# Edge-pass gather semaphores split by group and scoped to the pass, and the node MLP tail re-pipelined with a three-step lag

A Trainium2 kernel in raw Bass, reviewed for correctness before it was run.

## The reference

~~~python
import numpy as np
import jax
import jax.numpy as jnp
def _softmax(x, axis=-1):
    return jax.nn.softmax(x, axis=axis)
def _gelu(x):
    return jax.nn.gelu(x, approximate=True)
def _silu(x):
    return jax.nn.silu(x)
def _sigmoid(x):
    return jax.nn.sigmoid(x)
def _layernorm(x, axis=-1, eps=1e-05):
    m = jnp.mean(x, axis=axis, keepdims=True)
    v = jnp.var(x, axis=axis, keepdims=True)
    return (x - m) / jnp.sqrt(v + eps)
def _scatter_add(tgt, idx, src, axis=0):
    return tgt.at[idx].add(src)
def _segment_sum(src, seg, n):
    return jax.ops.segment_sum(src, seg, n)
kernel_name = 'mk_gnn_preln_d1_gnn_r8_e717e5'
def setup_inputs(seed: int=0):
    np.random.seed(seed)
    _w = jnp.asarray
    def _rec_inputs():
        import jax
        import jax.numpy as jnp
        _gk = jax.random.key(seed)
        x = -0.0003713 + 1 * jax.random.normal(jax.random.fold_in(_gk, 1), (6250, 128), jnp.float32)
        _s = jax.random.randint(jax.random.fold_in(_gk, 2), (100000,), 0, 6250, jnp.int32)
        _d = jax.random.randint(jax.random.fold_in(_gk, 3), (100000,), 0, 6250, jnp.int32)
        _loop = jnp.arange(6250, dtype=jnp.int32)
        src = jnp.concatenate([_s, _d, _loop])
        dst = jnp.concatenate([_d, _s, _loop])
        _o = jnp.argsort(dst, stable=True)
        src = src[_o]
        dst = dst[_o]
        edge_attr_64 = 0.000155561 + 1.00019 * jax.random.normal(jax.random.fold_in(_gk, 11), (206250, 64), jnp.float32)
        return (x, src, dst, edge_attr_64)
    x, src, dst, edge_attr_64 = _rec_inputs()
    def _L0_gnn_setup():
        import jax, jax.numpy as jnp
        import numpy as np
        N, E, D, ED = (12500, 75000, 128, 64)
        RMS_EPS = 1.1920929e-07
        DEG_POWER = 0.5
        key = jax.random.key(seed)
        ks = jax.random.split(key, 12)
        s = 0.05
        return {'x': jax.random.normal(ks[0], (N, D), jnp.float32), 'edge_index': jax.random.randint(ks[1], (2, E), 0, N, jnp.int32), 'edge_attr': jax.random.normal(ks[2], (E, ED), jnp.float32), 'W1n': jax.random.normal(ks[3], (D, D), jnp.float32) * s, 'b1n': jnp.zeros((D,), jnp.float32), 'W2n': jax.random.normal(ks[4], (D, D), jnp.float32) * s, 'b2n': jnp.zeros((D,), jnp.float32), 'W1e': jax.random.normal(ks[5], (ED, D), jnp.float32) * s, 'b1e': jnp.zeros((D,), jnp.float32), 'W2e': jax.random.normal(ks[6], (D, D), jnp.float32) * s, 'b2e': jnp.zeros((D,), jnp.float32), 'gin_eps': jnp.float32(0.0), 'rms_w': jnp.ones((D,), jnp.float32)}
    _L0_gnn_all = _L0_gnn_setup()
    _L0_gnn_in = {k: v for k, v in _L0_gnn_all.items() if k in ('W1n', 'b1n', 'W2n', 'b2n', 'W1e', 'b1e', 'W2e', 'b2e', 'gin_eps', 'rms_w')}
    del _L0_gnn_all
    return {'x': x, 'src': src, 'dst': dst, 'edge_attr_64': edge_attr_64, 'L0_gnn_W1n': _L0_gnn_in['W1n'], 'L0_gnn_b1n': _L0_gnn_in['b1n'], 'L0_gnn_W2n': _L0_gnn_in['W2n'], 'L0_gnn_b2n': _L0_gnn_in['b2n'], 'L0_gnn_W1e': _L0_gnn_in['W1e'], 'L0_gnn_b1e': _L0_gnn_in['b1e'], 'L0_gnn_W2e': _L0_gnn_in['W2e'], 'L0_gnn_b2e': _L0_gnn_in['b2e'], 'L0_gnn_gin_eps': _L0_gnn_in['gin_eps'], 'L0_gnn_rms_w': _L0_gnn_in['rms_w']}
def reference(x, src, dst, edge_attr_64, L0_gnn_W1n, L0_gnn_b1n, L0_gnn_W2n, L0_gnn_b2n, L0_gnn_W1e, L0_gnn_b1e, L0_gnn_W2e, L0_gnn_b2e, L0_gnn_gin_eps, L0_gnn_rms_w):
    import jax
    import jax.numpy as jnp
    def _L0_gnn_ref(x, edge_index, edge_attr, W1n, b1n, W2n, b2n, W1e, b1e, W2e, b2e, gin_eps, rms_w):
        import jax, jax.numpy as jnp
        import numpy as np
        N, E, D, ED = (12500, 75000, 128, 64)
        RMS_EPS = 1.1920929e-07
        DEG_POWER = 0.5
        src, dst = (edge_index[0], edge_index[1])
        n = x.shape[0]
        deg = jnp.maximum(jnp.zeros((n,), x.dtype).at[dst].add(1.0), 1.0)
        edge_weight = (deg[src] * deg[dst]) ** (-DEG_POWER)
        edge_msg = jax.nn.relu(edge_attr @ W1e + b1e) @ W2e + b2e
        messages = (x[src] + edge_msg) * edge_weight[:, None]
        agg = jax.ops.segment_sum(messages, dst, num_segments=n)
        combined = (1.0 + gin_eps) * x + agg
        h = jax.nn.relu(combined @ W1n + b1n) @ W2n + b2n
        out = h + x
        out = out * jax.lax.rsqrt(jnp.mean(out * out, axis=-1, keepdims=True) + RMS_EPS) * rms_w
        return out
    edge_index = jnp.stack([src, dst])
    h = jnp.maximum(_layernorm(x, axis=-1), 0.0)
    x = x + _L0_gnn_ref(h, edge_index, edge_attr_64, L0_gnn_W1n, L0_gnn_b1n, L0_gnn_W2n, L0_gnn_b2n, L0_gnn_W1e, L0_gnn_b1e, L0_gnn_W2e, L0_gnn_b2e, L0_gnn_gin_eps, L0_gnn_rms_w)
    return x
_drawn_inputs = setup_inputs
def setup_inputs(seed=0):
    import zlib
    import numpy as np
    out = dict(_drawn_inputs(seed))
    spreads = {'L0_gnn_b1n': (0.0, 1.396),
     'L0_gnn_b2n': (0.0, 0.606),
     'L0_gnn_b1e': (0.0, 2.0),
     'L0_gnn_b2e': (0.0, 2.0),
     'L0_gnn_rms_w': (1.0, 0.2)}
    factors = {'edge_attr_64': 8.0, 'L0_gnn_W1e': 8.0, 'L0_gnn_W2e': 3.995}
    for name, (base, spread) in spreads.items():
        noise = np.random.default_rng([zlib.crc32(name.encode()), seed]).standard_normal(out[name].shape)
        drawn = base * np.exp(spread * noise) if base else spread * noise
        out[name] = jnp.asarray(drawn.astype(out[name].dtype))
    for name, factor in factors.items():
        out[name] = (out[name] * factor).astype(out[name].dtype)
    return out
~~~

## The kernel before

This version passed the check below.

Parts that the change does not touch are left out, as marked.

~~~python
import concourse.bass as bass
from concourse import mybir
from contextlib import ExitStack
F32 = mybir.dt.float32
BF16 = mybir.dt.bfloat16
I32 = mybir.dt.int32
ALU = mybir.AluOpType
ACT = mybir.ActivationFunctionType
AX = mybir.AxisListType
N, E, D, ED = 6250, 206250, 128, 64
NB = 128
NBLK = -(-N // NB)
FULL = N // NB
REST = N - FULL * NB
T = 16
GT = 8
GP = GT // 2
NG = T // GT
CH = 128 * T
NC = -(-E // CH)
LAST = NC - 1
TAIL0 = E - CH
TWICE = LAST * CH - TAIL0
WIN = 128
NWIN = -(-N // WIN)
NCP = NC + NC % 2
LOW = 32
HIGH = WIN // LOW
NH = -(-N // LOW)
QT = T // 4
ROW = 1 + D
XW = ROW + D
ACCW = QT * LOW * NCP // 2
MASKED = -4096.0
EPS_LN = 1e-5
EPS_RMS = 1.1920929e-07
def build(nc, t):
    ctx = ExitStack()
    with ctx:
        def sb(name, shape, dt=F32):
            return ctx.enter_context(nc.sbuf_tensor(name, shape, dt))
        def sem(name, scope=ctx):
            return scope.enter_context(nc.semaphore(name))
        table = nc.dram_tensor("node_rows", (N, ROW), F32).ap()
# ... lines 45 to 81 left out
        bank = [ctx.enter_context(nc.psum_tensor(f"bank{i}", [128, 512], F32)) for i in range(8)]
# ... lines 83 to 115 left out
        with ExitStack() as st:
            (x_in, dst_in, w_in, bias_in, consts, dve, x_padded, summed_x, mean_ready, summed_sq, rstd_ready,
             std_ready, normed, h_done, found, total_ready, base_ready, base_ps, offset_ready, offset_ps,
             offset_copied, masked, b1n_ps, parts_ready, windows_done) = split_sems(
                "x_in dst_in w_in bias_in consts dve_step x_padded summed_x mean_ready summed_sq rstd_ready "
                "std_ready normed h_done found total_ready base_ready base_ps offset_ready offset_ps "
                "offset_copied masked b1n_ps parts_ready windows_done", st)
            block = st.enter_context(nc.Block())
            @block.sync
            def _(sp):
                sp.dma_start(dst_i[0:LAST, :], t["dst"][0:LAST * CH].rearrange("(c e) -> c e", e=CH)).then_inc(dst_in, 16)
                sp.dma_start(dst_i[LAST:NC, :], t["dst"][TAIL0:E].unsqueeze(0)).then_inc(dst_in, 16)
                for to, of in [
                    (w1e[0:ED, :], t["W1e"]), (w1e[ED:2 * ED, :], t["W1e"]), (w2e[:, :], t["W2e"]),
                    (w1n[:, :], t["W1n"]), (w2n[:, :], t["W2n"]), (b1n[:, :], t["b1n"].rearrange("o d -> d o")),
                    (b2e_col[:, :], t["b2e"].rearrange("o d -> d o")), (b2e_b[:, :], t["b2e"].broadcast_to((128, D))),
                    (rmsw_b[:, :], t["rms_w"].broadcast_to((128, D))), (eps1[:, :], t["eps"].broadcast_to((128, 1))),
                    (parts_f[:, 0, 0, :].rearrange("o (g d) -> o g d", d=D), t["b1e"].unsqueeze(1).broadcast_to((1, GP, D))),
                    (parts_f[:, 1, 0, :].rearrange("o (g d) -> o g d", d=D), t["b2n"].unsqueeze(1).broadcast_to((1, GP, D))),
                ]:
                    sp.dma_start(to, of).then_inc(w_in, 16)
                sp.wait_ge(parts_ready, 1)
                for b in range(2):
                    sp.dma_start(bias_split[:, b, :], parts[:, b, :, :]).then_inc(bias_in, 16)
                sp.wait_ge(bias_in, 32)
            @block.scalar
            def _(act):
                act.wait_ge(x_padded, 1)
                act.dma_start(x_sb[:, 0:FULL, :], t["x"][0:FULL * NB, :].rearrange("(k p) d -> p k d", p=NB)).then_inc(x_in, 16)
                act.dma_start(x_sb[0:REST, FULL, :], t["x"][FULL * NB:N, :]).then_inc(x_in, 16)
                act.wait_ge(x_in, 32)
                for k in range(NBLK):
                    ins = nc.scalar.activation(rows[:, k, 1:ROW], x_sb[:, k, :], ACT.Copy, accum_out=stat[:, 0, k:k + 1])
                ins.then_inc(summed_x, 1)
                act.wait_ge(mean_ready, 1)
                for k in range(NBLK):
                    ins = nc.scalar.activation(rows[:, k, 1:ROW], x_sb[:, k, :], ACT.Square, bias=stat[:, 1, k:k + 1],
                                               accum_out=stat[:, 2, k:k + 1])
                ins.then_inc(summed_sq, 1)
                act.wait_ge(rstd_ready, 1)
                nc.scalar.activation(stat[:, 2, :], stat[:, 2, :], ACT.Sqrt).then_inc(std_ready, 1)
                act.wait_ge(rstd_ready, 2)
                for k in range(NBLK):
                    ins = nc.scalar.activation(rows[:, k, 1:ROW], x_sb[:, k, :], ACT.Relu, bias=stat[:, 4, k:k + 1],
                                               scale=stat[:, 3, k:k + 1])
                ins.then_inc(normed, 1)
            @block.gpsimd
            def _(pool):
                nc.gpsimd.memset(ones[:, :], 1.0).then_inc(consts, 1)
                nc.gpsimd.iota(iota[:, :], pattern=[[1, WIN]], base=0, channel_multiplier=0,
                               allow_small_or_imprecise_dtypes=True).then_inc(consts, 1)
                nc.gpsimd.iota(iota_rep, pattern=[[1, LOW], [0, NCP]], base=0, channel_multiplier=0,
                               allow_small_or_imprecise_dtypes=True).then_inc(consts, 1)
                nc.gpsimd.iota(where_iota[:, :], pattern=[[LOW, NH + HIGH - 1]], base=-LOW * (HIGH - 1),
                               channel_multiplier=0, allow_small_or_imprecise_dtypes=True).then_inc(consts, 1)
                pool.wait_ge(consts, 4)
                nc.gpsimd.affine_select(out=ident[:, :], in_=ones[:, :], compare_op=ALU.is_equal, fill=0.0, base=0,
                                        pattern=[[-1, 128]], channel_multiplier=1).then_inc(consts, 1)
                pool.wait_ge(offset_copied, 1)
                nc.gpsimd.affine_select(out=rel[:, :, LAST], in_=rel[:, :, LAST], compare_op=ALU.is_ge,
                                        fill=MASKED, base=-TWICE, pattern=[[1, T]],
                                        channel_multiplier=T).then_inc(masked, 1)
                pool.wait_ge(normed, 1)
                pool.wait_ge(w_in, 192)
                nc.gpsimd.tensor_tensor(rows[:, :, 1:ROW], rows[:, :, 1:ROW],
                                        b2e_b[:, :].unsqueeze(1).broadcast_to((128, NBLK, D)), ALU.add).then_inc(h_done, 1)
            @block.tensor
            def _(pe):
                pe.wait_ge(consts, 5)
                pe.wait_ge(found, 1)
                for j in range(2):
                    mm = nc.tensor.matmul(bank[4][:, 0:1], ones[0:NC, :], outside[:, j:j + 1], start=j == 0, stop=j == 1)
                mm.then_inc(total_ready, 1)
                pe.wait_ge(base_ready, 1)
                nc.tensor.transpose(bank[5][0:1, 0:NC], base_c[:, :], ident[0:NC, 0:NC]).then_inc(base_ps, 1)
                pe.wait_ge(offset_ready, 1)
                for j in range(T):
                    mm = nc.tensor.transpose(bank[j // 4][:, j % 4 * NCP:j % 4 * NCP + NC], rel_c[:, j:CH:T], ident[0:NC, 0:NC])
                mm.then_inc(offset_ps, 1)
                pe.wait_ge(w_in, 192)
                nc.tensor.matmul(bank[6][:, 0:1], w1n[:, :], b2e_col[:, :], start=True, stop=True).then_inc(b1n_ps, 1)
            @block.vector
            def _(v):
# ... lines 199 to 227 left out
                for j in range(4):
                    ins = nc.vector.tensor_copy(rel[:, 4 * j:4 * j + 4, 0:NC],
                                                bank[j][:, 0:4 * NCP].rearrange("p (t c) -> p t c", t=4)[:, :, 0:NC])
                ins.then_inc(offset_copied, 1)
                v.wait_ge(consts, 5)
                nc.vector.tensor_tensor(fold[:, :], ident[:, 0:LOW], ident[:, LOW:2 * LOW], ALU.add).then_inc(dve, 1)
                n[0] += 1
                v.wait_ge(dve, n[0])
# ... lines 236 to 250 left out
                v.wait_ge(summed_x, 1)
                nc.vector.tensor_scalar(stat[:, 1, :], stat[:, 0, :], -1.0 / D, None, ALU.mult).then_inc(mean_ready, 1)
                v.wait_ge(summed_sq, 1)
                nc.vector.tensor_scalar(stat[:, 2, :], stat[:, 2, :], 1.0 / D, EPS_LN, ALU.mult, ALU.add).then_inc(rstd_ready, 1)
                v.wait_ge(std_ready, 1)
                step(nc.vector.reciprocal(stat[:, 3, :], stat[:, 2, :]))
                nc.vector.tensor_tensor(stat[:, 4, :], stat[:, 1, :], stat[:, 3, :], ALU.mult).then_inc(rstd_ready, 1)
                v.wait_ge(masked, 1)
        n_pass = nc.values_load(npass_i[0:1, 0:1], min_val=1, max_val=NWIN)
# ... lines 260 to 262 left out
        with ExitStack() as st:
# ... lines 264 to 266 left out
            def _(v):
                nc.vector.tensor_scalar(deg[:, :], deg[:, :], 1.0, None, ALU.max).then_inc(clipped, 1)
                v.wait_ge(root_ready, 1)
                nc.vector.reciprocal(deg[:, :], deg[:, :]).then_inc(dve, 1)
                v.wait_ge(dve, 1)
                for q in range(NB // LOW):
                    cols = deg[:, q:NH:NB // LOW]
                    nc.vector.tensor_copy(rows[q * LOW:(q + 1) * LOW, :, 0:1], cols.unsqueeze(2)).then_inc(spread, 1)
                nc.vector.tensor_scalar(npass_f[:, :], npass_f[:, :], float(WIN), None, ALU.mult).then_inc(dve, 1)
                v.wait_ge(dve, 2)
                nc.vector.tensor_scalar(rel[:, :, :], rel[:, :, :], npass_f[:, 0:1], None, ALU.add)
                nc.vector.memset(acc[:, :], 0.0)
            @block.scalar
            def _(act):
                act.wait_ge(clipped, 1)
                nc.scalar.activation(deg[:, :], deg[:, :], ACT.Sqrt).then_inc(root_ready, 1)
            @block.sync
            def _(sp):
                sp.wait_ge(spread, NB // LOW)
                sp.dma_start(table[0:FULL * NB, :].rearrange("(k p) w -> p k w", p=NB), rows[:, 0:FULL, :]).then_inc(stored, 16)
                sp.dma_start(table[FULL * NB:N, :], rows[0:REST, FULL, :]).then_inc(stored, 16)
                sp.wait_ge(stored, 32)
        gathered = [sem(f"gathered{u}") for u in range(2)]
        with nc.Fori(0, n_pass) as p:
            edge_pass(nc, p, t, table, rel, base_f, base_i, a_sb, idx, aT, edge_rows, onehot, iota, w1e, bias_split,
                      ones_bf, w2e, ident, win_sb, rT_sb, acc, bank, gathered)
        with ExitStack() as st:
            (staged, turned, scaled, combined, combT_ps, combT_ready, hidden_ps, hidden_ready, mlp_ps, out_ready,
             squared, ms_ready, rms_ready, inverse, normed, y_ready, stored) = split_sems(
                "staged turned scaled_sums combined combT_ps combT_ready hidden_ps hidden_ready mlp_ps out_ready "
                "squared ms_ready rms_ready inverse normed_out y_ready stored_out", st)
            block = st.enter_context(nc.Block())
            G = 4
            GROUPS = -(-NBLK // G)
            def pair():
                ap = scratch(2 * G * NB)
                return ap.rearrange("p (u g n) -> p u g n", u=2, g=G)
            o2[0] = 0
            stage, comb, combT, hidT, squares = pair(), pair(), pair(), pair(), pair()
            turned_b, combT_b, hidden_b, mlp_b = [[bank[2 * i + u][:, :].rearrange("p (g n) -> p g n", g=G) for u in range(2)]
                                                  for i in range(4)]
            norm = sb("norm", [128, 3, 2, G])
            def blocks(s):
                return NBLK - s * G if s is GROUPS - 1 else G
            def cols(s):
                return bass.ds(s * G, blocks(s))
            def groups(eng, one):
                one(0, 0, True, False, False)
                one(1, 1, True, True, False)
                with eng.Fori(1, (GROUPS - 1) // 2) as i:
                    for u in range(2):
                        one(2 * i + u, u, True, True, True)
                one(GROUPS - 1, 0, True, True, True)
                one(GROUPS, 1, False, True, True)
                one(GROUPS + 1, 0, False, False, True)
            @block.scalar
            def _(act):
                def one(s, u, now, before, earlier):
                    if now:
                        n = blocks(s)
                        nc.scalar.activation(stage[:, u, 0:n, :].rearrange("p g n -> p (g n)"), acc[:, bass.ds(s * (G * NB), n * NB)],
                                             ACT.Copy).then_inc(staged, 1)
                    if before:
                        p = GROUPS - 1 if s is GROUPS else s - 1
                        act.wait_ge(out_ready, p + 1)
                        for g in range(blocks(p)):
                            blk = bass.ds(p * G + g, 1)
                            ins = nc.scalar.activation(squares[:, 1 - u, g, :], rows[:, blk, 1:ROW].rearrange("p o d -> p (o d)"),
                                                       ACT.Square, accum_out=norm[:, 0, 1 - u, g:g + 1])
                        ins.then_inc(squared, 1)
                    if now:
                        act.wait_ge(combT_ps, s + 1)
                        nc.scalar.activation(combT[:, u, 0:n, :], combT_b[u][:, 0:n, :], ACT.Copy).then_inc(combT_ready, 1)
                        act.wait_ge(hidden_ps, s + 1)
                        nc.scalar.activation(hidT[:, u, 0:n, :], hidden_b[u][:, 0:n, :], ACT.Relu,
                                             bias=b1n[:, 0:1]).then_inc(hidden_ready, 1)
                    if before:
                        act.wait_ge(ms_ready, p + 1)
                        nc.scalar.activation(norm[:, 1, 1 - u, 0:blocks(p)], norm[:, 1, 1 - u, 0:blocks(p)], ACT.Sqrt).then_inc(rms_ready, 1)
                groups(act, one)
            @block.tensor
            def _(pe):
                def one(s, u, now, before, earlier):
                    if now:
                        n = blocks(s)
                        pe.wait_ge(staged, s + 1)
                        for g in range(n):
                            mm = nc.tensor.transpose(turned_b[u][:, g, :], stage[:, u, g, :], ident[:, :])
                        mm.then_inc(turned, 1)
                    if before:
                        p = GROUPS - 1 if s is GROUPS else s - 1
                        pe.wait_ge(hidden_ready, p + 1)
                        if earlier and not s is GROUPS + 1 and not (isinstance(s, int) and s < 3):
                            pe.wait_ge(out_ready, p - 1)
                        m = blocks(p)
                        nc.tensor.matmul(mlp_b[1 - u][:, 0:m, :], ones_bf[:, :], bias_split[:, 1, 0:m * D], start=True, stop=False)
                        for g in range(m):
                            mm = nc.tensor.matmul(mlp_b[1 - u][:, g, :], hidT[:, 1 - u, g, :], w2n[:, :], start=False, stop=g == m - 1)
                        mm.then_inc(mlp_ps, 1)
                    if now:
                        pe.wait_ge(combined, s + 1)
                        for g in range(n):
                            mm = nc.tensor.transpose(combT_b[u][:, g, :], comb[:, u, g, :], ident[:, :])
                        mm.then_inc(combT_ps, 1)
                        pe.wait_ge(combT_ready, s + 1)
                        nc.tensor.matmul(hidden_b[u][:, 0:n, :], w1n[:, :], combT[:, u, 0:n, :], start=True, stop=True).then_inc(hidden_ps, 1)
                groups(pe, one)
            @block.vector
            def _(v):
                def one(s, u, now, before, earlier):
                    if now:
                        n = blocks(s)
                        v.wait_ge(turned, s + 1)
                        nc.vector.tensor_tensor(comb[:, u, 0:n, :], turned_b[u][:, 0:n, :],
                                                rows[:, cols(s), 0:1].broadcast_to((128, n, D)), ALU.mult).then_inc(scaled, 1)
                        v.wait_ge(scaled, s + 1)
                        nc.vector.scalar_tensor_tensor(out=comb[:, u, 0:n, :], in0=rows[:, cols(s), 1:ROW], scalar=eps1[:, 0:1],
                                                       in1=comb[:, u, 0:n, :], op0=ALU.mult, op1=ALU.add).then_inc(combined, 1)
                    if earlier:
                        e = GROUPS - 1 if s is GROUPS + 1 else s - 2
                        v.wait_ge(rms_ready, e + 1)
                        nc.vector.reciprocal(norm[:, 2, u, 0:blocks(e)], norm[:, 1, u, 0:blocks(e)]).then_inc(inverse, 1)
                        v.wait_ge(inverse, e + 1)
                        for g in range(blocks(e)):
                            blk = bass.ds(e * G + g, 1)
                            out = rows[:, blk, 1:ROW].rearrange("p o d -> p (o d)")
                            ins = nc.vector.scalar_tensor_tensor(out=out, in0=out, scalar=norm[:, 2, u, g:g + 1], in1=rmsw_b[:, :],
                                                                 op0=ALU.mult, op1=ALU.mult)
                        ins.then_inc(normed, 1)
                    if before:
                        p = GROUPS - 1 if s is GROUPS else s - 1
                        m = blocks(p)
                        v.wait_ge(mlp_ps, p + 1)
                        nc.vector.tensor_tensor(rows[:, cols(p), 1:ROW], mlp_b[1 - u][:, 0:m, :], rows[:, cols(p), 1:ROW],
                                                ALU.add).then_inc(out_ready, 1)
                        v.wait_ge(squared, p + 1)
                        nc.vector.tensor_scalar(norm[:, 1, 1 - u, 0:m], norm[:, 0, 1 - u, 0:m], 1.0 / D, EPS_RMS,
                                                ALU.mult, ALU.add).then_inc(ms_ready, 1)
                groups(v, one)
            @block.gpsimd
            def _(pool):
                def one(e):
                    pool.wait_ge(normed, e + 1)
                    nc.gpsimd.tensor_tensor(x_sb[:, cols(e), :], x_sb[:, cols(e), :], rows[:, cols(e), 1:ROW],
                                            ALU.add).then_inc(y_ready, 1)
                with pool.Fori(0, GROUPS - 1) as e:
                    one(e)
                one(GROUPS - 1)
            @block.sync
            def _(sp):
                with sp.Fori(0, GROUPS - 1) as e:
                    sp.wait_ge(y_ready, e + 1)
                    sp.dma_start(t["out"][bass.ds(e * (G * NB), G * NB), :].rearrange("(k p) d -> p k d", p=NB),
                                 x_sb[:, bass.ds(e * G, G), :]).then_inc(stored, 16)
                sp.wait_ge(y_ready, GROUPS)
                sp.dma_start(t["out"][FULL * NB:N, :], x_sb[0:REST, FULL, :]).then_inc(stored, 16)
                sp.wait_ge(stored, 16 * GROUPS)
def clear(nc, sems):
    nc.all_engine_barrier()
# ... lines 426 to 428 left out
def degree_pass(nc, rel, base_all, rel_i, low_bf, high_bf, iota_rep, low_oh, high_oh, zeros_bf, counts,
                counts_c, fold, where, where_iota, deg, bank):
    with ExitStack() as st:
        names = "dve_step high_ready low_ready low_used counts_ready folded folded_ready where_ready placed"
        sems = [st.enter_context(nc.semaphore(n)) for n in names.split()]
        (dve, high_ready, low_ready, low_used, counts_ready, folded, folded_ready, where_ready, placed) = sems
        PC = QT * HIGH
        BC = 512 // PC
        with nc.Block() as block:
            @block.tensor
            def _(pe):
# ... lines 440 to 443 left out
                for q in range(T // QT):
                    pe.wait_ge(low_ready, q + 1)
                    for c in range(NC):
                        at = c % BC * PC
                        mm = nc.tensor.matmul(
                            bank[c // BC][:, at:at + PC].rearrange("p (j h) -> p j h", h=HIGH),
                            low_oh[q % 2][:, :, :, c], high_oh[:, q * QT:(q + 1) * QT, :, c], start=False,
                            stop=q == T // QT - 1, skip_group_check=True)
                    mm.then_inc(low_used, 1)
                pe.wait_ge(counts_ready, 1)
                for h in range(HIGH):
                    mm = nc.tensor.matmul(bank[4][0:NC, h * LOW:(h + 1) * LOW], counts[:, h, :], fold[:, :], start=True, stop=True)
                mm.then_inc(folded, 1)
                pe.wait_ge(folded_ready, 1)
                pe.wait_ge(where_ready, 1)
                for h in range(HIGH):
                    mm = nc.tensor.matmul(bank[5][0:LOW, 0:NH], counts_c[:, h, :], where[:, HIGH - 1 - h:HIGH - 1 - h + NH],
                                          start=h == 0, stop=h == HIGH - 1)
                mm.then_inc(placed, 1)
            @block.vector
            def _(v):
                n = [0]
                def step(ins):
                    n[0] += 1
                    ins.then_inc(dve, 1)
                    v.wait_ge(dve, n[0])
                step(nc.vector.tensor_copy(rel_i, rel[:, :, :]))
# ... lines 471 to 478 left out
                for q in range(T // QT):
                    if q >= 2:
                        v.wait_ge(low_used, q - 1)
                    for j in range(QT):
                        ins = nc.vector.tensor_tensor(
                            low_oh[q % 2][:, j, :, :], low_bf[:, q * QT + j, :].unsqueeze(1).broadcast_to((128, LOW, NCP)),
                            iota_rep, ALU.is_equal)
                    ins.then_inc(low_ready, 1)
                nc.vector.tensor_scalar(where[:, :], where_iota[:, :], base_all[:, 0:1], None, ALU.is_equal).then_inc(where_ready, 1)
                v.wait_ge(low_used, T // QT)
                for j in range(QT):
                    for b in range(-(-NC // BC)):
                        c0, c1 = b * BC, min(NC, b * BC + BC)
                        p = slice(j * LOW, (j + 1) * LOW)
                        ins = nc.vector.tensor_copy(
                            counts[p, :, c0:c1],
                            bank[b][p, 0:(c1 - c0) * PC].rearrange("p (c j h) -> p j h c", j=QT, h=HIGH)[:, j, :, :])
                ins.then_inc(counts_ready, 1)
                v.wait_ge(folded, 1)
                nc.vector.tensor_copy(counts_c, bank[4][0:NC, 0:HIGH * LOW].rearrange("p (h l) -> p h l", h=HIGH)).then_inc(folded_ready, 1)
                v.wait_ge(placed, 1)
                nc.vector.tensor_tensor(deg[:, :], deg[:, :], bank[5][0:LOW, 0:NH], ALU.add)
                nc.vector.tensor_scalar(rel[:, :, :], rel[:, :, :], float(-WIN), None, ALU.add)
                nc.vector.tensor_scalar(base_all[:, :], base_all[:, :], float(WIN), None, ALU.add)
        clear(nc, sems)
def low_oh_i(low_oh):
    return low_oh[0].rearrange("p t n c -> p (t n c)").bitcast(I32)[:, 0:T * NCP].rearrange("p (t c) -> p t c", t=T)
def edge_pass(nc, p, t, table, rel, base_f, base_i, a_sb, idx, aT, edge_rows, onehot, iota, w1e, bias_split,
              ones_bf, w2e, ident, win_sb, rT_sb, acc, bank, gathered):
    with ExitStack() as st:
        def sem(name):
            return st.enter_context(nc.semaphore(name))
        in_pass = [(LAST // 2 + 1) * T * 16, LAST // 2 * T * 16]
        before = [p * in_pass[u] for u in range(2)]
        starts_ready = sem("starts_ready")
        a_in = [sem(f"a_in{u}") for u in range(2)]
        idx_in = [sem(f"idx_in{u}") for u in range(2)]
        slot_free = sem("slot_free")
        aT_ps = sem("aT_ps")
        aT_ready = sem("aT_ready")
        z_ps = sem("z_ps")
        r_ready = sem("r_ready")
        onehot_ready = sem("onehot_ready")
        summed = sem("summed")
        win_ready = sem("win_ready")
        rT_ps = sem("rT_ps")
        rT_ready = sem("rT_ready")
        win_ps = sem("win_ps")
        added = sem("added")
        every = [starts_ready, *a_in, *idx_in, slot_free, aT_ps, aT_ready, z_ps, r_ready, onehot_ready, summed,
                 win_ready, rT_ps, rT_ready, win_ps, added]
        aT_bank = bank[0:2]
        z_bank = bank[2:4]
        sum_bank = [bank[4][:, 0:2 * D], bank[5][:, 0:2 * D]]
        rT_bank, win_bank = bank[6][:, 0:WIN], bank[7][:, 0:WIN]
        def chunks(eng, one):
            one(0, 0, 0)
            one(1, 1, 1)
            with eng.Fori(1, LAST // 2) as i:
                for u in range(2):
                    one(2 * i + u, u, 2)
            one(LAST, 0, 2)
        with nc.Block() as block:
            @block.sync
            def _(sp):
                def one(c, u, past):
                    start = TAIL0 if c is LAST else c * CH
                    if past == 2:
                        sp.wait_ge(gathered[u], before[u] + (c - u) * (8 * T))
                    sp.dma_start(idx[:, u, :], t["src"][bass.ds(start, CH)].rearrange("(p t) -> p t", t=T)).then_inc(idx_in[u], 16)
                    if past == 2:
                        sp.wait_ge(aT_ps, (c - 1) * NG)
                    sp.dma_start(a_sb[:, u, :, :], t["attr"][bass.ds(start, CH), :].rearrange("(p t) d -> p t d", t=T)).then_inc(a_in[u], 16)
                chunks(sp, one)
            @block.gpsimd
            def _(pool):
                def one(c, u, past):
                    pool.wait_ge(idx_in[u], (c - u) * 8 + 16)
                    if past == 2:
                        pool.wait_ge(summed, (c - 1) * NG)
                        pool.sem_inc(slot_free, 1)
                    for j in range(T):
                        nc.gpsimd.indirect_dma_start(
                            out=edge_rows[:, u, j, 0:ROW], out_offset=None, in_=table,
                            in_offset=bass.IndirectOffsetOnAxis(ap=idx[:, u, j:j + 1], axis=0)).then_inc(gathered[u], 16)
                chunks(pool, one)
                for u in range(2):
                    pool.wait_ge(gathered[u], before[u] + in_pass[u])
            @block.tensor
            def _(pe):
                def edge_mlp(q, slot, first):
                    pe.wait_ge(aT_ready, q + 1)
                    if not first:
                        pe.wait_ge(r_ready, q)
                    for odd in range(2):
                        nc.tensor.matmul(z_bank[odd][:, :], ones_bf[:, :], bias_split[:, 0, :], start=True, stop=False)
                    for j in range(GP):
                        for odd in range(2):
                            half = slice(odd * ED, odd * ED + ED)
                            mm = nc.tensor.matmul(z_bank[odd][:, j * D:(j + 1) * D], aT[half, slot, j, :],
                                                  w1e[half, :], start=False, stop=j == GP - 1)
                    mm.then_inc(z_ps, 1)
                def sum_group(c, u, g, first):
                    q = c * NG + g
                    pe.wait_ge(onehot_ready, q + 1)
                    pe.wait_ge(r_ready, q + 1)
                    if g == 0 and not first:
                        pe.wait_ge(win_ready, c - 1)
                    for j in range(GT):
                        k = g * GT + j
                        mm = nc.tensor.matmul(sum_bank[u], onehot[:, g % 2, j, :], edge_rows[:, u, k, 1:XW],
                                              start=k == 0, stop=k == T - 1)
                    mm.then_inc(summed, 1)
                def turn_relu(c):
                    pe.wait_ge(win_ready, c + 1)
                    nc.tensor.transpose(rT_bank, win_sb[:, D:2 * D], ident[:, :]).then_inc(rT_ps, 1)
                def window(c, first):
                    pe.wait_ge(rT_ready, c + 1)
                    if not first:
                        pe.wait_ge(added, c)
                    nc.tensor.matmul(win_bank, w2e[:, :], rT_sb[:, :], start=True, stop=False)
                    nc.tensor.matmul(win_bank, win_sb[:, 0:D], ident[:, :], start=False, stop=True).then_inc(win_ps, 1)
                def one(c, u, past):
                    for g in range(NG):
                        q = c * NG + g
                        if g == 0:
                            pe.wait_ge(a_in[u], (c - u) * 8 + 16)
                        if not (past == 0 and g < 2):
                            pe.wait_ge(aT_ready, q - 1)
                        for j in range(GP):
                            k = g * GT + 2 * j
                            mm = nc.tensor.transpose(aT_bank[g % 2][:, j * 128:(j + 1) * 128],
                                                     a_sb[:, u, k:k + 2, :].rearrange("p j d -> p (j d)"), ident[:, :])
                        mm.then_inc(aT_ps, 1)
                        if not (past == 0 and g == 0):
                            edge_mlp(q - 1, (g + 1) % 2, past == 0)
# ... lines 615 to 634 left out
            @block.scalar
            def _(act):
                def relu(c, u, g, free):
                    act.wait_ge(z_ps, c * NG + g + 1)
                    if g == 0 and free:
                        act.wait_ge(summed, (c - 1) * NG)
                    for odd in range(2):
                        ins = nc.scalar.activation(
                            edge_rows[:, u, g * GT + odd:(g + 1) * GT:2, ROW:XW],
                            z_bank[odd][:, :].rearrange("p (j d) -> p j d", d=D), ACT.Relu)
                    ins.then_inc(r_ready, 1)
                def one(c, u, past):
                    for g in range(NG):
                        q = c * NG + g
                        act.wait_ge(aT_ps, q + 1)
                        if not (past == 0 and g < 2):
                            act.wait_ge(z_ps, q - 1)
                        nc.scalar.activation(aT[:, g % 2, :, :],
                                             aT_bank[g % 2][:, :].rearrange("p (j n) -> p j n", n=128),
                                             ACT.Copy).then_inc(aT_ready, 1)
                        if g > 0:
                            relu(c, u, g - 1, past == 2)
# ... lines 657 to 661 left out
            def _(v):
                def read_sums(c, u):
                    v.wait_ge(summed, (c + 1) * NG)
                    nc.vector.tensor_copy(win_sb[:, :], sum_bank[u]).then_inc(win_ready, 1)
                def read_rT(c):
                    v.wait_ge(rT_ps, c + 1)
                    nc.vector.tensor_copy(rT_sb[:, :], rT_bank).then_inc(rT_ready, 1)
                def add_window(c, first):
                    base = v.value_load(base_i[0:1, c:c + 1] if isinstance(c, int) else base_i[0:1, bass.ds(c, 1)],
                                        min_val=0, max_val=N - 1)
                    v.wait_ge(win_ps, c + 1)
                    if not first:
                        v.wait_ge(added, c)
                    nc.vector.tensor_tensor(acc[:, bass.ds(base, WIN)], acc[:, bass.ds(base, WIN)], win_bank,
                                            ALU.add).then_inc(added, 1)
                nc.vector.tensor_copy(base_i[:, :], base_f[:, :]).then_inc(starts_ready, 1)
                v.wait_ge(starts_ready, 1)
                def one(c, u, past):
                    if past == 2:
                        add_window(c - 2, False)
                    v.wait_ge(gathered[u], before[u] + ((c - u) * (8 * T) + 16 * T))
                    for g in range(NG):
                        q = c * NG + g
                        if not (past == 0 and g < 2):
                            v.wait_ge(summed, q - 1)
                        for j in range(GT):
                            k = g * GT + j
                            s_edge = edge_rows[:, u, k, 0:1]
                            ins = nc.vector.tensor_scalar(onehot[:, g % 2, j, :], iota[:, :],
                                                          rel[:, k, bass.ds(c, 1)], s_edge, ALU.is_equal, ALU.mult)
                        ins.then_inc(onehot_ready, 1)
                        if past >= 1 and g == 0:
                            read_sums(c - 1, 1 - u)
# ... lines 695 to 709 left out
def kernel(**inputs):
# ... lines 711 to 723 left out
    for name, (given, shape) in layout.items():
        a = _np.ascontiguousarray(inputs[given]).reshape(shape)
        arrays[f"in_{name}"] = a
        t[name] = nc.dram_tensor(f"in_{name}", shape, _mybir.dt.from_np(a.dtype), kind="ExternalInput").ap()
    t["out"] = nc.dram_tensor("out", (N, D), F32, kind="ExternalOutput").ap()
# ... lines 729 to 732 left out
~~~

## The change

The edge pass now counts gathers with one semaphore per slot and per half-chunk, so the one-hot build can start after the first eight gathers. These semaphores live inside the pass and are reset and cleared with the rest. The node phase is rescheduled as a deeper software pipeline. In each step the engines handle group s at the front, s-1 in the MLP, s-2 in the residual and square sum, and s-3 in the final scaling, so no engine waits long on another. The small tail load of `dst` is also issued ahead of the large one.

~~~diff
--- before.py
+++ after.py
@@ -122,10 +122,10 @@
                 "offset_copied masked b1n_ps parts_ready windows_done", st)
             block = st.enter_context(nc.Block())
             @block.sync
             def _(sp):
+                sp.dma_start(dst_i[LAST:NC, :], t["dst"][TAIL0:E].unsqueeze(0)).then_inc(dst_in, 16)
                 sp.dma_start(dst_i[0:LAST, :], t["dst"][0:LAST * CH].rearrange("(c e) -> c e", e=CH)).then_inc(dst_in, 16)
-                sp.dma_start(dst_i[LAST:NC, :], t["dst"][TAIL0:E].unsqueeze(0)).then_inc(dst_in, 16)
                 for to, of in [
                     (w1e[0:ED, :], t["W1e"]), (w1e[ED:2 * ED, :], t["W1e"]), (w2e[:, :], t["W2e"]),
                     (w1n[:, :], t["W1n"]), (w2n[:, :], t["W2n"]), (b1n[:, :], t["b1n"].rearrange("o d -> d o")),
                     (b2e_col[:, :], t["b2e"].rearrange("o d -> d o")), (b2e_b[:, :], t["b2e"].broadcast_to((128, D))),
@@ -285,12 +285,11 @@
                 sp.wait_ge(spread, NB // LOW)
                 sp.dma_start(table[0:FULL * NB, :].rearrange("(k p) w -> p k w", p=NB), rows[:, 0:FULL, :]).then_inc(stored, 16)
                 sp.dma_start(table[FULL * NB:N, :], rows[0:REST, FULL, :]).then_inc(stored, 16)
                 sp.wait_ge(stored, 32)
-        gathered = [sem(f"gathered{u}") for u in range(2)]
-        with nc.Fori(0, n_pass) as p:
-            edge_pass(nc, p, t, table, rel, base_f, base_i, a_sb, idx, aT, edge_rows, onehot, iota, w1e, bias_split,
-                      ones_bf, w2e, ident, win_sb, rT_sb, acc, bank, gathered)
+        with nc.Fori(0, n_pass) as _:
+            edge_pass(nc, t, table, rel, base_f, base_i, a_sb, idx, aT, edge_rows, onehot, iota, w1e, bias_split,
+                      ones_bf, w2e, ident, win_sb, rT_sb, acc, bank)
         with ExitStack() as st:
             (staged, turned, scaled, combined, combT_ps, combT_ready, hidden_ps, hidden_ready, mlp_ps, out_ready,
              squared, ms_ready, rms_ready, inverse, normed, y_ready, stored) = split_sems(
                 "staged turned scaled_sums combined combT_ps combT_ready hidden_ps hidden_ready mlp_ps out_ready "
@@ -305,105 +304,114 @@
             stage, comb, combT, hidT, squares = pair(), pair(), pair(), pair(), pair()
             turned_b, combT_b, hidden_b, mlp_b = [[bank[2 * i + u][:, :].rearrange("p (g n) -> p g n", g=G) for u in range(2)]
                                                   for i in range(4)]
             norm = sb("norm", [128, 3, 2, G])
-            def blocks(s):
-                return NBLK - s * G if s is GROUPS - 1 else G
-            def cols(s):
-                return bass.ds(s * G, blocks(s))
-            def groups(eng, one):
-                one(0, 0, True, False, False)
-                one(1, 1, True, True, False)
-                with eng.Fori(1, (GROUPS - 1) // 2) as i:
+            def blocks(e):
+                return NBLK - e * G if isinstance(e, int) and e == GROUPS - 1 else G
+            def cols(e):
+                return bass.ds(e * G, blocks(e))
+            def live(e):
+                return not isinstance(e, int) or 0 <= e < GROUPS
+            LAG = 3
+            LOOP = (2, (GROUPS - 2) // 2)
+            def steps(eng, one):
+                for s in range(2 * LOOP[0]):
+                    one(s, s % 2)
+                with eng.Fori(*LOOP) as i:
                     for u in range(2):
-                        one(2 * i + u, u, True, True, True)
-                one(GROUPS - 1, 0, True, True, True)
-                one(GROUPS, 1, False, True, True)
-                one(GROUPS + 1, 0, False, False, True)
+                        one(2 * i + u, u)
+                for s in range(2 * LOOP[1], GROUPS + LAG):
+                    one(s, s % 2)
             @block.scalar
             def _(act):
-                def one(s, u, now, before, earlier):
-                    if now:
+                def to_stage(e, u):
+                    n = blocks(e)
+                    nc.scalar.activation(stage[:, u, 0:n, :].rearrange("p g n -> p (g n)"), acc[:, bass.ds(e * (G * NB), n * NB)],
+                                         ACT.Copy).then_inc(staged, 1)
+                def one(s, u):
+                    if live(s - 2):
+                        e = s - 2
+                        act.wait_ge(out_ready, e + 1)
+                        for g in range(blocks(e)):
+                            blk = bass.ds(e * G + g, 1)
+                            ins = nc.scalar.activation(squares[:, u, g, :], rows[:, blk, 1:ROW].rearrange("p o d -> p (o d)"),
+                                                       ACT.Square, accum_out=norm[:, 0, u, g:g + 1])
+                        ins.then_inc(squared, 1)
+                    if live(s - 1):
+                        n = blocks(s - 1)
+                        act.wait_ge(hidden_ps, s)
+                        nc.scalar.activation(hidT[:, 1 - u, 0:n, :], hidden_b[1 - u][:, 0:n, :], ACT.Relu,
+                                             bias=b1n[:, 0:1]).then_inc(hidden_ready, 1)
+                    if live(s):
                         n = blocks(s)
-                        nc.scalar.activation(stage[:, u, 0:n, :].rearrange("p g n -> p (g n)"), acc[:, bass.ds(s * (G * NB), n * NB)],
-                                             ACT.Copy).then_inc(staged, 1)
-                    if before:
-                        p = GROUPS - 1 if s is GROUPS else s - 1
-                        act.wait_ge(out_ready, p + 1)
-                        for g in range(blocks(p)):
-                            blk = bass.ds(p * G + g, 1)
-                            ins = nc.scalar.activation(squares[:, 1 - u, g, :], rows[:, blk, 1:ROW].rearrange("p o d -> p (o d)"),
-                                                       ACT.Square, accum_out=norm[:, 0, 1 - u, g:g + 1])
-                        ins.then_inc(squared, 1)
-                    if now:
                         act.wait_ge(combT_ps, s + 1)
                         nc.scalar.activation(combT[:, u, 0:n, :], combT_b[u][:, 0:n, :], ACT.Copy).then_inc(combT_ready, 1)
-                        act.wait_ge(hidden_ps, s + 1)
-                        nc.scalar.activation(hidT[:, u, 0:n, :], hidden_b[u][:, 0:n, :], ACT.Relu,
-                                             bias=b1n[:, 0:1]).then_inc(hidden_ready, 1)
-                    if before:
-                        act.wait_ge(ms_ready, p + 1)
-                        nc.scalar.activation(norm[:, 1, 1 - u, 0:blocks(p)], norm[:, 1, 1 - u, 0:blocks(p)], ACT.Sqrt).then_inc(rms_ready, 1)
-                groups(act, one)
+                    if live(s + 1):
+                        to_stage(s + 1, 1 - u)
+                    if live(s - 2):
+                        act.wait_ge(ms_ready, s - 1)
+                        nc.scalar.activation(norm[:, 1, u, 0:blocks(s - 2)], norm[:, 1, u, 0:blocks(s - 2)], ACT.Sqrt).then_inc(rms_ready, 1)
+                to_stage(0, 0)
+                steps(act, one)
             @block.tensor
             def _(pe):
-                def one(s, u, now, before, earlier):
-                    if now:
-                        n = blocks(s)
+                def one(s, u):
+                    if live(s):
                         pe.wait_ge(staged, s + 1)
-                        for g in range(n):
+                        for g in range(blocks(s)):
                             mm = nc.tensor.transpose(turned_b[u][:, g, :], stage[:, u, g, :], ident[:, :])
                         mm.then_inc(turned, 1)
-                    if before:
-                        p = GROUPS - 1 if s is GROUPS else s - 1
-                        pe.wait_ge(hidden_ready, p + 1)
-                        if earlier and not s is GROUPS + 1 and not (isinstance(s, int) and s < 3):
-                            pe.wait_ge(out_ready, p - 1)
-                        m = blocks(p)
+                    if live(s - 1):
+                        m = blocks(s - 1)
+                        pe.wait_ge(combT_ready, s)
+                        nc.tensor.matmul(hidden_b[1 - u][:, 0:m, :], w1n[:, :], combT[:, 1 - u, 0:m, :], start=True,
+                                         stop=True).then_inc(hidden_ps, 1)
+                    if live(s):
+                        pe.wait_ge(combined, s + 1)
+                        for g in range(blocks(s)):
+                            mm = nc.tensor.transpose(combT_b[u][:, g, :], comb[:, u, g, :], ident[:, :])
+                        mm.then_inc(combT_ps, 1)
+                    if live(s - 1):
+                        pe.wait_ge(hidden_ready, s)
+                        if not (isinstance(s, int) and s < 3):
+                            pe.wait_ge(out_ready, s - 2)
                         nc.tensor.matmul(mlp_b[1 - u][:, 0:m, :], ones_bf[:, :], bias_split[:, 1, 0:m * D], start=True, stop=False)
                         for g in range(m):
                             mm = nc.tensor.matmul(mlp_b[1 - u][:, g, :], hidT[:, 1 - u, g, :], w2n[:, :], start=False, stop=g == m - 1)
                         mm.then_inc(mlp_ps, 1)
-                    if now:
-                        pe.wait_ge(combined, s + 1)
-                        for g in range(n):
-                            mm = nc.tensor.transpose(combT_b[u][:, g, :], comb[:, u, g, :], ident[:, :])
-                        mm.then_inc(combT_ps, 1)
-                        pe.wait_ge(combT_ready, s + 1)
-                        nc.tensor.matmul(hidden_b[u][:, 0:n, :], w1n[:, :], combT[:, u, 0:n, :], start=True, stop=True).then_inc(hidden_ps, 1)
-                groups(pe, one)
+                steps(pe, one)
             @block.vector
             def _(v):
-                def one(s, u, now, before, earlier):
-                    if now:
+                def one(s, u):
+                    if live(s - 2):
+                        m = blocks(s - 2)
+                        v.wait_ge(mlp_ps, s - 1)
+                        nc.vector.tensor_tensor(rows[:, cols(s - 2), 1:ROW], mlp_b[u][:, 0:m, :], rows[:, cols(s - 2), 1:ROW],
+                                                ALU.add).then_inc(out_ready, 1)
+                    if live(s):
                         n = blocks(s)
                         v.wait_ge(turned, s + 1)
                         nc.vector.tensor_tensor(comb[:, u, 0:n, :], turned_b[u][:, 0:n, :],
                                                 rows[:, cols(s), 0:1].broadcast_to((128, n, D)), ALU.mult).then_inc(scaled, 1)
                         v.wait_ge(scaled, s + 1)
                         nc.vector.scalar_tensor_tensor(out=comb[:, u, 0:n, :], in0=rows[:, cols(s), 1:ROW], scalar=eps1[:, 0:1],
                                                        in1=comb[:, u, 0:n, :], op0=ALU.mult, op1=ALU.add).then_inc(combined, 1)
-                    if earlier:
-                        e = GROUPS - 1 if s is GROUPS + 1 else s - 2
+                    if live(s - 2):
+                        v.wait_ge(squared, s - 1)
+                        nc.vector.tensor_scalar(norm[:, 1, u, 0:m], norm[:, 0, u, 0:m], 1.0 / D, EPS_RMS,
+                                                ALU.mult, ALU.add).then_inc(ms_ready, 1)
+                    if live(s - LAG):
+                        e = s - LAG
                         v.wait_ge(rms_ready, e + 1)
-                        nc.vector.reciprocal(norm[:, 2, u, 0:blocks(e)], norm[:, 1, u, 0:blocks(e)]).then_inc(inverse, 1)
+                        nc.vector.reciprocal(norm[:, 2, 1 - u, 0:blocks(e)], norm[:, 1, 1 - u, 0:blocks(e)]).then_inc(inverse, 1)
                         v.wait_ge(inverse, e + 1)
                         for g in range(blocks(e)):
                             blk = bass.ds(e * G + g, 1)
                             out = rows[:, blk, 1:ROW].rearrange("p o d -> p (o d)")
-                            ins = nc.vector.scalar_tensor_tensor(out=out, in0=out, scalar=norm[:, 2, u, g:g + 1], in1=rmsw_b[:, :],
+                            ins = nc.vector.scalar_tensor_tensor(out=out, in0=out, scalar=norm[:, 2, 1 - u, g:g + 1], in1=rmsw_b[:, :],
                                                                  op0=ALU.mult, op1=ALU.mult)
                         ins.then_inc(normed, 1)
-                    if before:
-                        p = GROUPS - 1 if s is GROUPS else s - 1
-                        m = blocks(p)
-                        v.wait_ge(mlp_ps, p + 1)
-                        nc.vector.tensor_tensor(rows[:, cols(p), 1:ROW], mlp_b[1 - u][:, 0:m, :], rows[:, cols(p), 1:ROW],
-                                                ALU.add).then_inc(out_ready, 1)
-                        v.wait_ge(squared, p + 1)
-                        nc.vector.tensor_scalar(norm[:, 1, 1 - u, 0:m], norm[:, 0, 1 - u, 0:m], 1.0 / D, EPS_RMS,
-                                                ALU.mult, ALU.add).then_inc(ms_ready, 1)
-                groups(v, one)
+                steps(v, one)
             @block.gpsimd
             def _(pool):
                 def one(e):
                     pool.wait_ge(normed, e + 1)
@@ -502,18 +510,17 @@
                 nc.vector.tensor_scalar(base_all[:, :], base_all[:, :], float(WIN), None, ALU.add)
         clear(nc, sems)
 def low_oh_i(low_oh):
     return low_oh[0].rearrange("p t n c -> p (t n c)").bitcast(I32)[:, 0:T * NCP].rearrange("p (t c) -> p t c", t=T)
-def edge_pass(nc, p, t, table, rel, base_f, base_i, a_sb, idx, aT, edge_rows, onehot, iota, w1e, bias_split,
-              ones_bf, w2e, ident, win_sb, rT_sb, acc, bank, gathered):
+def edge_pass(nc, t, table, rel, base_f, base_i, a_sb, idx, aT, edge_rows, onehot, iota, w1e, bias_split,
+              ones_bf, w2e, ident, win_sb, rT_sb, acc, bank):
     with ExitStack() as st:
         def sem(name):
             return st.enter_context(nc.semaphore(name))
-        in_pass = [(LAST // 2 + 1) * T * 16, LAST // 2 * T * 16]
-        before = [p * in_pass[u] for u in range(2)]
         starts_ready = sem("starts_ready")
         a_in = [sem(f"a_in{u}") for u in range(2)]
         idx_in = [sem(f"idx_in{u}") for u in range(2)]
+        gathered = [[sem(f"gathered{u}{g}") for g in range(NG)] for u in range(2)]
         slot_free = sem("slot_free")
         aT_ps = sem("aT_ps")
         aT_ready = sem("aT_ready")
         z_ps = sem("z_ps")
@@ -524,9 +531,9 @@
         rT_ps = sem("rT_ps")
         rT_ready = sem("rT_ready")
         win_ps = sem("win_ps")
         added = sem("added")
-        every = [starts_ready, *a_in, *idx_in, slot_free, aT_ps, aT_ready, z_ps, r_ready, onehot_ready, summed,
+        every = [starts_ready, *a_in, *idx_in, *gathered[0], *gathered[1], slot_free, aT_ps, aT_ready, z_ps, r_ready, onehot_ready, summed,
                  win_ready, rT_ps, rT_ready, win_ps, added]
         aT_bank = bank[0:2]
         z_bank = bank[2:4]
         sum_bank = [bank[4][:, 0:2 * D], bank[5][:, 0:2 * D]]
@@ -543,9 +550,9 @@
             def _(sp):
                 def one(c, u, past):
                     start = TAIL0 if c is LAST else c * CH
                     if past == 2:
-                        sp.wait_ge(gathered[u], before[u] + (c - u) * (8 * T))
+                        sp.wait_ge(summed, (c - 1) * NG)
                     sp.dma_start(idx[:, u, :], t["src"][bass.ds(start, CH)].rearrange("(p t) -> p t", t=T)).then_inc(idx_in[u], 16)
                     if past == 2:
                         sp.wait_ge(aT_ps, (c - 1) * NG)
                     sp.dma_start(a_sb[:, u, :, :], t["attr"][bass.ds(start, CH), :].rearrange("(p t) d -> p t d", t=T)).then_inc(a_in[u], 16)
@@ -559,12 +566,14 @@
                         pool.sem_inc(slot_free, 1)
                     for j in range(T):
                         nc.gpsimd.indirect_dma_start(
                             out=edge_rows[:, u, j, 0:ROW], out_offset=None, in_=table,
-                            in_offset=bass.IndirectOffsetOnAxis(ap=idx[:, u, j:j + 1], axis=0)).then_inc(gathered[u], 16)
+                            in_offset=bass.IndirectOffsetOnAxis(ap=idx[:, u, j:j + 1], axis=0)).then_inc(gathered[u][j // GT], 16)
                 chunks(pool, one)
                 for u in range(2):
-                    pool.wait_ge(gathered[u], before[u] + in_pass[u])
+                    for g in range(NG):
+                        pool.wait_ge(gathered[u][g], (LAST // 2 + 1 - u) * GT * 16)
+                nc.gpsimd.dma_reset()
             @block.tensor
             def _(pe):
                 def edge_mlp(q, slot, first):
                     pe.wait_ge(aT_ready, q + 1)
@@ -678,10 +687,10 @@
                 v.wait_ge(starts_ready, 1)
                 def one(c, u, past):
                     if past == 2:
                         add_window(c - 2, False)
-                    v.wait_ge(gathered[u], before[u] + ((c - u) * (8 * T) + 16 * T))
                     for g in range(NG):
+                        v.wait_ge(gathered[u][g], (c - u) * (8 * GT) + 16 * GT)
                         q = c * NG + g
                         if not (past == 0 and g < 2):
                             v.wait_ge(summed, q - 1)
                         for j in range(GT):
~~~

## The check

The check is the build for the chip, then a run in the instruction-level simulator with its race detector on. The run must end, and the outputs must be finite and agree with the reference within bounds. The ways it can end:

A. it passes
B. a data race: two accesses to the same memory (SBUF, PSUM or DRAM) that nothing orders, a PSUM bank conflict among them
C. a semaphore race: a wait that different increments can meet, or an increment or clear that is not ordered with a wait and can change what the wait sees
D. deadlock or hang: instructions wait on each other for ever, whether the build finds the cycle, the simulator stops, or the run times out
E. NaN or inf turns up in an output or on the way
F. wrong values: finite, but they differ from the reference by more than the check allows
G. a read of memory that was never written or still holds another tile's data, or an access out of bounds
H. the build refuses the kernel: no space, an operand or instruction that the hardware rules do not allow, or a check of the builder such as low-precision accumulation
I. the chip stops the program with an error

## The review, before the run

**Gather counts.** NC = 101 and LAST = 100, so slot 0 serves 51 chunks and slot 1 serves 50. Each chunk adds 8·16 = 128 to `gathered[u][g]`.
- The vector wait `(c - u) * (8 * GT) + 16 * GT` gives 128, 256, … per visit, which matches.
- The final wait `(LAST // 2 + 1 - u) * GT * 16` gives 6528 and 6400, which matches.
- Chunk c+2 gathers only after `summed` covers chunk c. No later increment can therefore meet an earlier wait.
- Group g's one-hots and matmuls read only rows k in g·8..g·8+7, and `j // GT` assigns those rows to the same semaphore.

**idx reuse.** SP now waits on `summed, (c - 1) * NG` instead of on the gathers. Both sum groups of chunk c-2 follow `onehot_ready`, which follows both gather waits, so the read of `idx` is ordered before the overwrite.

The new wait also holds back the attribute load. PE must therefore sum group 2c-3 before it waits on `a_in` at step 2c. `edge_mlp(q-1)` waits for `r_ready` q-1, so the natural place for `sum_group(q-2)` is step q. Group 2c-3 is then summed at step 2c-1, before that wait. Those lines are not shown; a lag of three would deadlock, but the two one-hot slots fit a lag of two.

**Clearing SWDGE semaphores.** This is the least trusted place. The Trainium skill's DMA page says a DMA semaphore must be 0 at its first DMA use. Pool waits for every gather, then runs `nc.gpsimd.dma_reset()`. `clear` then starts with an all-engine barrier, and `every` lists all four semaphores. The order is right. What remains is whether the call accepts no arguments and how the simulator models it.

**Node pipeline, trip counts.** GROUPS = 13 and LOOP = (2, 5). Steps 0–3 are unrolled, 4–9 are looped and 10–15 are unrolled. In the loop, s-3 ≥ 1 and s+1 ≤ 10, so treating every symbolic group as live and four blocks wide is correct. Group 12 (one block) is reached only through Python integers. Each stage runs 13 times, and the last `normed` comes at s = 15.

**Deadlock walk, step s.**
- Turned s+1 needs `staged` from ACT step s-1.
- Hidden s needs `combT_ready` from step s-1.
- `combT_ps` s+1 needs `combined` s+1, which needs turned s+1.
- The MLP needs `hidden_ready` s (same step, after hidden) and `out_ready` s-2 (vector step s-1).
- `ms_ready` s-1 needs `squared` s-1, which needs `out_ready` s-1, which needs `mlp_ps` s-1 from PE step s-1.
- `rms_ready` s-2 comes from ACT step s-1.

No cycle appears, and the end steps 12–15 close as well.

**Double-buffer reuse.**
- `stage[1-u]`: ACT has waited on `combT_ps` s+1, past the transpose of group s-1. Safe.
- `turned_b[u]`: PE waited on `combined` s in the previous step. Safe.
- `comb[u]`: turned s+1 follows `staged` s+1, which follows `combT_ps` s. Safe.
- `combT_b[u]`: PE waits on `combT_ready` s just before. Safe.
- `combT[u]`: ACT waits on `hidden_ps` s just before. Safe.
- `hidden_b[1-u]`: PE waited on `hidden_ready` s-1. Safe.
- `hidT[1-u]`: `out_ready` s-1 implies `mlp_ps` s-1. Safe.
- `mlp_b[1-u]`: `pe.wait_ge(out_ready, s - 2)`, skipped only for s < 3, where the bank is fresh. Safe.
- `norm` parity: s-2 uses u and s-3 uses 1-u, in all three planes. Refills follow `ms_ready` and `inverse`.
- `rows`: residual, square and final scaling of one group are chained by `out_ready`, `squared` and `rms_ready`.

Each PSUM pair has its own banks, and one reading engine per bank is ordered against PE, so no bank conflict was found.

**Rest.** Swapping the two `dst` loads keeps the total of 32 on `dst_in` and disjoint rows. The node phase reads `acc` up to column 6272 of 6528. The arithmetic is unchanged.

Chances: A 78, B 4, C 5, D 4, E 1, F 1, G 1, H 5, I 1.
Forecast: A.

## The result

The version passed the check.

## Why

**Gathers split by half-chunk.** Slot 0 serves 51 chunks and slot 1 serves 50, because NC is 101. Each chunk adds 8 × 16 = 128 to each of its two semaphores. The vector wait `v.wait_ge(gathered[u][g], (c - u) * (8 * GT) + 16 * GT)` asks for 128, 256 and so on, one step per visit.

The eight gathers of a group share a semaphore, and only their full count is waited for. Chunk c+2's gathers cannot fill in for chunk c's, because the pool still runs `pool.wait_ge(summed, (c - 1) * NG)` before issuing them. The Trainium skill's page "DMA: Bandwidth & Descriptors" says why this matters: an intermediate count does not say which bytes have landed.

The final waits use `(LAST // 2 + 1 - u) * GT * 16`, which is 6528 and 6400. Without the `- u`, slot 1 would wait for 6528 and receive 6400, so the pool would hang (not run).

**Reuse of `idx`.** SP now waits on `summed` instead of on the gathers. The two sums of chunk c-2 follow their `onehot_ready`, and those follow both gather waits. The descriptors have therefore been used before `idx[:, u, :]` is overwritten. A wait one group lower would leave the second half of the gathers open (not run).

SP is in order, so this wait also delays the attribute load. PE must have summed group 2c-3 before it waits for `a_in` at group 2c. The lines that place `sum_group` are left out; that the run ended shows they place it early enough.

**Clearing.** The old semaphores lived outside the pass loop, and `before` carried their counts from pass to pass. The new ones are meant to start every pass at zero; the rest of `clear` is left out. The pool waits for all gathers, calls `nc.gpsimd.dma_reset()`, and `every` hands the four semaphores to `clear`, which begins with an all-engine barrier. Left out of `every`, they would keep their counts unless `dma_reset` zeroes them, and a second pass would find its waits already met (not run).

**Node pipeline.** GROUPS is 13 and `LOOP` is (2, 5). Steps 0–3 and 10–15 are unrolled and 4–9 run in the loop. Inside the loop the groups touched run from 1 to 10, all with four blocks, so a symbolic `blocks(e)` may return G. Group 12, with one block, meets only Python integers. Each stage runs 13 times.

In each step an engine waits either on the step before or on an instruction that is earlier in the same step's chain. In code order PE's MLP matmul comes after its transposes. It waits for `hidden_ready` s, which ACT gives in step s after `hidden_ps` s, and PE issued that higher up.

The reuse of `mlp_b[1 - u]` is ordered by `pe.wait_ge(out_ready, s - 2)`. It is ordered a second time: ACT waits for `out_ready` s-1 before it gives `hidden_ready` s. The exemption `s < 3` is harmless because neither bank holds an earlier group's result at s = 1 and s = 2.

**What is not settled.** The average degree is 33, so a chunk of 2048 sorted edges spans about 62 nodes, well inside a window of 128. If `n_pass` counts such windows, these inputs take a single pass. The lines that compute it are left out. The cleared semaphores would then never have been used for a second trip. What `dma_reset` does is not shown either.

## On a chip

The simulator accepted the reset and clear of semaphores that software-generated DMAs increment; nothing shown tells how `dma_reset` behaves on a chip. The Trainium skill's page "DMA: Bandwidth & Descriptors" requires such a semaphore to be 0 at its first use, and by the count above a second pass probably did not run here.

## The review in hindsight

The forecast was right, and counting decided it: 51 and 50 chunks per slot against 6528 and 6400, six looped steps (three trips of two) over groups that are all full, and a wait-by-wait walk of one node step. The test of the attribute load was the sharpest part. It saw that the new SP wait also holds back `a_sb`, worked out that PE must have summed group 2c-3, and said that the deciding lines were left out.

There is one gap, which does not affect the forecast. The review named the clear and `dma_reset` as the place of least trust but did not ask how often the pass loop runs. From the printed input sizes a chunk spans about 62 nodes, so the second trip, which needs the cleared counts, is probably not exercised. Its account of `mlp_b`, by the explicit `out_ready` wait and a fresh bank for s < 3, was right; ACT's own wait implies that explicit wait as well.

## What to carry to other kernels

When one semaphore is split into several, recount increments per slot and per part, last odd chunk included, and check that no later transfer can supply the missing counts. When a wait is replaced by one on a later event, follow the in-order engine to everything it issues afterwards. When semaphores move inside a loop, ask how many trips the test inputs give: a pass after one trip says nothing of the second.
